# Rescheduled draining step on TensorE and VectorE, with the separate router product removed

A Trainium2 kernel in raw Bass, reviewed for correctness before it was run.

## The reference

~~~python
import numpy as np
import jax
import jax.numpy as jnp
def _softmax(x, axis=-1):
    return jax.nn.softmax(x, axis=axis)
def _gelu(x):
    return jax.nn.gelu(x, approximate=True)
def _silu(x):
    return jax.nn.silu(x)
def _sigmoid(x):
    return jax.nn.sigmoid(x)
def _layernorm(x, axis=-1, eps=1e-05):
    m = jnp.mean(x, axis=axis, keepdims=True)
    v = jnp.var(x, axis=axis, keepdims=True)
    return (x - m) / jnp.sqrt(v + eps)
def _scatter_add(tgt, idx, src, axis=0):
    return tgt.at[idx].add(src)
def _segment_sum(src, seg, n):
    return jax.ops.segment_sum(src, seg, n)
kernel_name = 'mk_lm_tower_d1_tok_ids1024_r4_6319af'
def setup_inputs(seed: int=0):
    np.random.seed(seed)
    _w = jnp.asarray
    def _rec_inputs():
        import jax
        import jax.numpy as jnp
        _rk = jax.random.key(seed)
        x = jax.random.randint(jax.random.fold_in(_rk, 1), (16, 512), 0, 12564, jnp.int32)
        return x
    x = _rec_inputs()
    def _L0_tok_setup():
        import jax, jax.numpy as jnp
        import numpy as np
        VOCAB = 50257
        NUM_DIM = 256
        BATCH = 4
        SEQ = 1024
        key = jax.random.key(seed)
        k_tok, k_w, k_b = jax.random.split(key, 3)
        tokens = jax.random.randint(k_tok, (BATCH, SEQ), 0, VOCAB)
        weight = jax.random.normal(k_w, (NUM_DIM, VOCAB), dtype=jnp.float32) * 0.02
        bias = jax.random.normal(k_b, (NUM_DIM,), dtype=jnp.float32) * 0.02
        return {'tokens': tokens, 'weight': weight, 'bias': bias}
    _L0_tok_all = _L0_tok_setup()
    _L0_tok_in = {k: v for k, v in _L0_tok_all.items() if k in ('weight', 'bias')}
    del _L0_tok_all
    def _L0_attn_setup():
        import jax, jax.numpy as jnp
        import numpy as np
        H = 16
        EPS = 1e-12
        def _l2norm(t):
            n = jnp.sqrt(jnp.sum(t * t, axis=-1, keepdims=True))
            return t / jnp.maximum(n, EPS)
        key = jax.random.key(seed)
        ks = jax.random.split(key, 7)
        B, L, D = (2, 512, 256)
        s = 0.02
        return {'x': jax.random.normal(ks[0], (B, L, D), dtype=jnp.float32), 'Wq': jax.random.normal(ks[1], (D, D), dtype=jnp.float32) * s, 'Wk': jax.random.normal(ks[2], (D, D), dtype=jnp.float32) * s, 'Wv': jax.random.normal(ks[3], (D, D), dtype=jnp.float32) * s, 'Wo': jax.random.normal(ks[4], (D, D), dtype=jnp.float32) * s, 'Wb': jax.random.normal(ks[5], (D, H), dtype=jnp.float32) * s, 'bb': jnp.zeros((H,), dtype=jnp.float32)}
    _L0_attn_all = _L0_attn_setup()
    _L0_attn_in = {k: v for k, v in _L0_attn_all.items() if k in ('Wq', 'Wk', 'Wv', 'Wo', 'Wb', 'bb')}
    del _L0_attn_all
    def _L0_ffn_setup():
        import jax, jax.numpy as jnp
        import numpy as np
        B, S, D = (8, 1024, 256)
        E, R, K = (6, 16, 2)
        key = jax.random.key(seed)
        ks = jax.random.split(key, 9)
        sc = 0.02
        return {'x': jax.random.normal(ks[0], (B, S, D), jnp.float32), 'base_W': jax.random.normal(ks[1], (D, D), jnp.float32) * sc, 'base_b': jax.random.normal(ks[2], (D,), jnp.float32) * sc, 'shared_A': jax.random.normal(ks[3], (R, D), jnp.float32) * sc, 'shared_B': jax.random.normal(ks[4], (D, R), jnp.float32) * sc, 'routed_A': jax.random.normal(ks[5], (E, R, D), jnp.float32) * sc, 'routed_B': jax.random.normal(ks[6], (E, D, R), jnp.float32) * sc, 'router_W': jax.random.normal(ks[7], (E, D), jnp.float32) * sc, 'router_b': jax.random.normal(ks[8], (E,), jnp.float32) * sc}
    _L0_ffn_all = _L0_ffn_setup()
    _L0_ffn_in = {k: v for k, v in _L0_ffn_all.items() if k in ('base_W', 'base_b', 'shared_A', 'shared_B', 'routed_A', 'routed_B', 'router_W', 'router_b')}
    del _L0_ffn_all
    return {'x': x, 'L0_tok_weight': _L0_tok_in['weight'], 'L0_tok_bias': _L0_tok_in['bias'], 'L0_attn_Wq': _L0_attn_in['Wq'], 'L0_attn_Wk': _L0_attn_in['Wk'], 'L0_attn_Wv': _L0_attn_in['Wv'], 'L0_attn_Wo': _L0_attn_in['Wo'], 'L0_attn_Wb': _L0_attn_in['Wb'], 'L0_attn_bb': _L0_attn_in['bb'], 'L0_ffn_base_W': _L0_ffn_in['base_W'], 'L0_ffn_base_b': _L0_ffn_in['base_b'], 'L0_ffn_shared_A': _L0_ffn_in['shared_A'], 'L0_ffn_shared_B': _L0_ffn_in['shared_B'], 'L0_ffn_routed_A': _L0_ffn_in['routed_A'], 'L0_ffn_routed_B': _L0_ffn_in['routed_B'], 'L0_ffn_router_W': _L0_ffn_in['router_W'], 'L0_ffn_router_b': _L0_ffn_in['router_b']}
def reference(x, L0_tok_weight, L0_tok_bias, L0_attn_Wq, L0_attn_Wk, L0_attn_Wv, L0_attn_Wo, L0_attn_Wb, L0_attn_bb, L0_ffn_base_W, L0_ffn_base_b, L0_ffn_shared_A, L0_ffn_shared_B, L0_ffn_routed_A, L0_ffn_routed_B, L0_ffn_router_W, L0_ffn_router_b):
    import jax
    import jax.numpy as jnp
    def _L0_tok_ref(tokens, weight, bias):
        import jax, jax.numpy as jnp
        import numpy as np
        VOCAB = 50257
        NUM_DIM = 256
        BATCH = 4
        SEQ = 1024
        table = weight.T
        return jnp.take(table, tokens, axis=0) + bias
    def _L0_attn_ref(x, Wq, Wk, Wv, Wo, Wb, bb):
        import jax, jax.numpy as jnp
        import numpy as np
        H = 16
        EPS = 1e-12
        def _l2norm(t):
            n = jnp.sqrt(jnp.sum(t * t, axis=-1, keepdims=True))
            return t / jnp.maximum(n, EPS)
        B, L, Dm = x.shape
        Dh = Dm // H
        q = (x @ Wq).reshape(B, L, H, Dh)
        k = (x @ Wk).reshape(B, L, H, Dh)
        v = (x @ Wv).reshape(B, L, H, Dh)
        beta = jax.nn.sigmoid(x @ Wb + bb)
        q = _l2norm(q)
        k = _l2norm(k)
        scores = jnp.einsum('blhd,bthd->bhlt', q, k)
        scores = scores * beta.transpose(0, 2, 1)[:, :, None, :]
        mask = jnp.tril(jnp.ones((L, L), dtype=scores.dtype))
        scores = scores * mask
        out = jnp.einsum('bhlt,bthe->blhe', scores, v).reshape(B, L, Dm)
        return out @ Wo
    def _L0_ffn_ref(x, base_W, base_b, shared_A, shared_B, routed_A, routed_B, router_W, router_b):
        import jax, jax.numpy as jnp
        import numpy as np
        B, S, D = (8, 1024, 256)
        E, R, K = (6, 16, 2)
        base_out = jax.lax.stop_gradient(jnp.einsum('bsi,oi->bso', x, base_W) + base_b)
        shared_out = jnp.einsum('bsr,or->bso', jnp.einsum('bsi,ri->bsr', x, shared_A), shared_B)
        logits = jnp.einsum('bsi,ei->bse', x, router_W) + router_b
        gate = jax.nn.softmax(logits, axis=-1)
        topk_w, topk_i = jax.lax.top_k(gate, K)
        sparse_w = jnp.sum(jax.nn.one_hot(topk_i, E, dtype=gate.dtype) * topk_w[..., None], axis=-2)
        sparse_w = sparse_w / (jnp.sum(sparse_w, axis=-1, keepdims=True) + 1e-06)
        h = jnp.einsum('bsi,eri->bser', x, routed_A)
        routed_outs = jnp.einsum('bser,eor->bseo', h, routed_B)
        routed_out = jnp.einsum('bseo,bse->bso', routed_outs, sparse_w)
        return base_out + shared_out + routed_out
    h = _L0_tok_ref(x, L0_tok_weight, L0_tok_bias)
    h = h + _L0_attn_ref(_layernorm(h, axis=-1), L0_attn_Wq, L0_attn_Wk, L0_attn_Wv, L0_attn_Wo, L0_attn_Wb, L0_attn_bb)
    h = h + _L0_ffn_ref(_layernorm(h, axis=-1), L0_ffn_base_W, L0_ffn_base_b, L0_ffn_shared_A, L0_ffn_shared_B, L0_ffn_routed_A, L0_ffn_routed_B, L0_ffn_router_W, L0_ffn_router_b)
    return h
_drawn_inputs = setup_inputs
def setup_inputs(seed=0):
    import zlib
    import numpy as np
    out = dict(_drawn_inputs(seed))
    spreads = {'L0_attn_bb': (0.0, 0.1)}
    factors = {'L0_ffn_base_b': 5.886,
     'L0_ffn_shared_A': 4.305,
     'L0_ffn_shared_B': 3.906,
     'L0_ffn_routed_A': 6.566,
     'L0_ffn_routed_B': 6.297,
     'L0_ffn_router_W': 8.0,
     'L0_ffn_router_b': 8.0}
    for name, (base, spread) in spreads.items():
        noise = np.random.default_rng([zlib.crc32(name.encode()), seed]).standard_normal(out[name].shape)
        drawn = base * np.exp(spread * noise) if base else spread * noise
        out[name] = jnp.asarray(drawn.astype(out[name].dtype))
    for name, factor in factors.items():
        out[name] = (out[name] * factor).astype(out[name].dtype)
    return out
~~~

## The kernel before

This version passed the check below.

Parts that the change does not touch are left out, as marked.

~~~python
import numpy as np
import concourse.bass as bass
from concourse import mybir
F32 = mybir.dt.float32
BF16 = mybir.dt.bfloat16
F32R = mybir.dt.float32r
U32 = mybir.dt.uint32
ALU = mybir.AluOpType
ACT = mybir.ActivationFunctionType
AX = mybir.AxisListType
P = 128
SEQS = 16
L = 512
T = L // P
D = 256
KH = D // P
H = 16
DH = D // H
HM = H // KH
PAIRS = H // 2
UNITS = 4
UH = H // UNITS
E = 6
R = 16
AR = E * R + R
NR = AR + E
BR = AR + 1
VZ = 48
EPS_LN = 1e-5
EPS_NORM2 = 1e-12 ** 2
LN_SCALE = 65536.0
ROOT_SCALE = 256.0
RANK_EPS = 1e-6
FRONT = ["q0", "q1", "k0", "k1", "v0", "v1", "n0", "v2", "v3", "n1", "t0", "t1", "t2", "t3"]
FRONT_ACT = [u for u in FRONT if u[0] != "n"]
NF, NFA = len(FRONT), len(FRONT_ACT)
GATE_STEPS = 12
KNORM_STEPS = 3
Q_ORDER = {"high": 0, "middle": 1, "low": 2}
K_ORDER = {"high": 2, "middle": 1, "low": 0}
Q_BLOCKS = [(0, 3, 0), (3, 2, 0), (5, 1, 0)]
K_BLOCKS = [(0, 3, 0), (3, 2, 1), (5, 1, 2)]
BLOCKS = 6
PARTS = 3
STACK_INCS = 16 * (len(Q_BLOCKS) + len(K_BLOCKS))
SR = DH * BLOCKS
# ... lines 47 to 77 left out
def build(nc, tokens, table, tok_bias, w_q, w_k, w_vb, bb, w_o, w_base, w_ar, w_b, router_b,
          ident_in, causal_in, headmask_in, order_in, scratch, out):
    from contextlib import ExitStack
    with ExitStack() as ctx:
        def sb(name, shape, dt=F32):
            return ctx.enter_context(nc.sbuf_tensor(name, shape, dt))
        def ps(name, shape):
            return ctx.enter_context(nc.psum_tensor(name, shape, F32))
        def sem(name):
            return ctx.enter_context(nc.semaphore(name))
# ... lines 88 to 148 left out
        yn = sb("yn", [P, T, D])
        yT = sb("yT", [P, KH, L])
        logit = sb("logit", [P, T, E])
        lmax = sb("lmax", [P, T])
        lsub = sb("lsub", [P, T, E])
# ... lines 154 to 164 left out
        front = [ps(f"front{i}", [P, L]) for i in range(2)]
        score = [ps(f"score{i}", [P, UH, P]) for i in range(2)]
        oT = ps("oT", [P, KH, P])
        kv = ps("kv", [P, KH, P])
        tok = ps("tok", [P, D])
        cps = ps("cps", [P, L])
        loaded = sem("loaded")
        idx_loaded = sem("idx_loaded")
# ... lines 173 to 185 left out
        xn_ready = sem("xn_ready")
        yn_ready = sem("yn_ready")
        pad_set = sem("pad_set")
        vz_ready = sem("vz_ready")
        qlow_ready = sem("qlow_ready")
        klow_ready = sem("klow_ready")
        qsq_low_ready = sem("qsq_low_ready")
        x_low_ready = sem("x_low_ready")
        x_turned = sem("x_turned")
        front_ready = sem("front_ready")
        scored = sem("scored")
        oT_ready = sem("oT_ready")
        kv_ready = sem("kv_ready")
        wo_ready = sem("wo_ready")
        cps_ready = sem("cps_ready")
        router_ready = sem("router_ready")
        ffn_ready = sem("ffn_ready")
        front_out = sem("front_out")
        x_out = sem("x_out")
        h_ready = sem("h_ready")
        xn_ready_act = sem("xn_ready_act")
        qmid_ready = sem("qmid_ready")
        kmid_ready = sem("kmid_ready")
        qsq_high_ready = sem("qsq_high_ready")
        ln1_done = sem("ln1_done")
        rstd1_ready = sem("rstd1_ready")
        qln_done = sem("qln_done")
        rq_ready = sem("rq_ready")
        ez_ready = sem("ez_ready")
        kln_done = sem("kln_done")
        rk_ready = sem("rk_ready")
        ln2_done = sem("ln2_done")
        rstd2_ready = sem("rstd2_ready")
        yn_ready_act = sem("yn_ready_act")
        cps_out = sem("cps_out")
        elog_ready = sem("elog_ready")
        vec_set = sem("vec_set")
# ... lines 223 to 237 left out
        h2_ready = sem("h2_ready")
        stats2 = sem("stats2")
        var2_ready = sem("var2_ready")
        nmr2_ready = sem("nmr2_ready")
        gating = sem("gating")
        out_ready = sem("out_ready")
        vec_stood = sem("vec_stood")
        def ffn_bank(a, b, t):
            if a:
                return (tok if t % 2 else cps)[:, 0:D]
            if b:
                return front[t // 2][:, t % 2 * D:(t % 2 + 1) * D]
            return front[t][:, 0:D] if t < 2 else (kv, oT)[t - 2][:].rearrange("p k l -> p (k l)")
        def y_bank(b, k):
            return cps if b or k == 0 else score[0][:].rearrange("p u l -> p (u l)")
        def router_place(b):
            if b:
                return cps[:, 0:T * NR].rearrange("p (t n) -> p t n", n=NR)[:, :, AR:NR]
            return score[1][:].rearrange("p u l -> p (u l)")[:, 0:T * E].rearrange("p (t e) -> p t e", e=E)
        out_t = out.rearrange("(s t p) d -> s p t d", s=SEQS, t=T)
        loads = [(wvb[:], w_vb.rearrange("(k p) m -> p k m", p=P)), (causal[:], causal_in),
                 (headmask[:], headmask_in), (bbeta[:], bb.partition_broadcast(P)),
                 (wo[:], w_o.rearrange("(k p) m -> p k m", p=P)),
                 (wbase[:], w_base.rearrange("(k p) m -> p k m", p=P)),
                 (war[:], w_ar.rearrange("(k p) m -> p k m", p=P)), (wb[:], w_b),
                 (brouter[:], router_b.partition_broadcast(P)),
                 (order[:].rearrange("p i a j -> p (i a j)"), order_in.partition_broadcast(P))]
        LOADED = 16 * len(loads)
        with nc.Block() as block:
            @block.sync
            def _(sp):
                sp.dma_start(idx_all[:], tokens).then_inc(idx_loaded, 16)
                sp.dma_start(bias_tok[:], tok_bias.partition_broadcast(P)).then_inc(bias_loaded, 16)
                sp.dma_start(ident[:], ident_in).then_inc(ident_loaded, 16)
# ... lines 272 to 287 left out
                def run(n, a, b, c):
# ... lines 289 to 291 left out
                    if c:
                        if b:
                            sp.wait_ge(out_ready, c.at(T, T))
                            sp.dma_start(out_t[c.number], h2[c.parity][:]).then_inc(stored, 16)
                        else:
                            for t in range(T):
                                sp.wait_ge(out_ready, c.at(T, t + 1))
# ... lines 299 to 302 left out
            def _(pool):
                def gather(n):
# ... lines 305 to 307 left out
                    for t in range(T):
                        nc.gpsimd.indirect_dma_start(
                            out=rows[:, t, :], out_offset=None, in_=table,
                            in_offset=bass.IndirectOffsetOnAxis(ap=idx[:, t:t + 1], axis=0),
                        ).then_inc(gathered, 16)
# ... lines 313 to 326 left out
                def run(n, a, b, c):
# ... lines 328 to 369 left out
                    if b:
                        pool.wait_ge(nmr2_ready, b.at(1, 1))
                        wait_for(pool, cps_ready, b.at(4, -2))
                        stand(pool, pool_stood)
                        for t in range(T // 2):
# ... lines 375 to 378 left out
            def _(act):
# ... lines 380 to 422 left out
                def take_y(b, c, k):
                    act.wait_ge(cps_ready, c.at(4, k + 1))
                    nc.scalar.activation(yT[:, k, :], y_bank(b, k)[:, 0:L], ACT.Copy).then_inc(cps_out, 1)
                def turned_out(n, k):
                    act.wait_ge(x_turned, n.at(KH, k + 1))
# ... lines 428 to 442 left out
                def run(n, a, b, c):
# ... lines 444 to 478 left out
                    if c:
                        act.wait_ge(cps_ready, c.at(4, 4))
                        nc.scalar.activation(awT[:], cps[0:BR, :], ACT.Copy).then_inc(cps_out, 1)
                    if a:
                        for t in range(1, T):
# ... lines 484 to 502 left out
                    if b:
                        act.wait_ge(nmr2_ready, b.at(1, 1))
                        wait_for(act, cps_ready, b.at(4, -2))
                        for t in range(T // 2, T):
                            nc.scalar.activation(yn[:, t, :], h2[b.parity][:, t, :], ACT.Identity,
# ... lines 508 to 511 left out
            def _(dve):
# ... lines 513 to 519 left out
                def mask(b, t, *units):
                    for u in units:
# ... lines 522 to 524 left out
                        nc.vector.tensor_tensor(
                            probs[:, u, :, :], score[u % 2][:],
                            causal[:].unsqueeze(1).broadcast_to([P, UH, P]), ALU.mult).then_inc(masked, 1)
                def attn_out(b, t):
                    dve.wait_ge(oT_ready, b.at(T, t + 1))
# ... lines 530 to 535 left out
                def state_out(b, t):
                    dve.wait_ge(kv_ready, b.at(T - 1, t + 1))
                    nc.vector.tensor_tensor(state[:], kv[:], headmask[:].unsqueeze(1).broadcast_to([P, KH, P]),
                                            ALU.mult).then_inc(state_ready, 1)
                def residual1(b, t):
                    dve.wait_ge(wo_ready, b.at(T, t + 1))
                    if t == 0:
                        wait_for(dve, stored, b.at(16, -16))
                    nc.vector.tensor_tensor(h2[b.parity][:, t, :], tok[:], h[b.parity][:, t, :],
                                            ALU.add).then_inc(h2_ready, 1)
                    dve.wait_ge(h2_ready, b.at(T, t + 1))
                    nc.vector.bn_stats(st2[:, t, :], h2[b.parity][:, t, :]).then_inc(stats2, 1)
                def residual2(a, b, c, t):
                    dve.wait_ge(ffn_ready, c.at(T, t + 1))
                    y = h2[c.parity][:, t, :]
                    nc.vector.tensor_tensor(y, ffn_bank(a, b, t), y, ALU.add).then_inc(out_ready, 1)
                def clamp_q(a, m):
                    name = f"n{m}"
                    dve.wait_ge(front_ready, a.at(NF, FRONT.index(name) + 1))
                    nc.vector.tensor_scalar(rq[a.parity][:, m, :], front[FRONT.index(name) % 2][:], EPS_NORM2, None,
                                            ALU.max).then_inc(qn2_ready, 1)
                def gate_a(b, c):
                    if b:
                        dve.wait_ge(cps_ready, c.at(4, 3))
                    else:
                        dve.wait_ge(router_ready, 1)
                    nc.vector.tensor_tensor(logit[:], router_place(b), brouter[:].unsqueeze(1).broadcast_to([P, T, E]),
                                            ALU.add).then_inc(gating, 1)
                    dve.wait_ge(gating, c.at(GATE_STEPS, 1))
                    nc.vector.tensor_reduce(lmax[:], logit[:], AX.X, ALU.max).then_inc(gating, 1)
                    dve.wait_ge(gating, c.at(GATE_STEPS, 2))
                    nc.vector.tensor_tensor(lsub[:], logit[:], lmax[:].unsqueeze(2).broadcast_to([P, T, E]),
                                            ALU.subtract).then_inc(gating, 1)
                    for n, op in enumerate((ALU.is_gt, ALU.is_ge)):
                        last = nc.vector.tensor_tensor(
                            above[:, :, :, n, :], logit[:].unsqueeze(2).broadcast_to([P, T, E, E]),
                            logit[:].unsqueeze(3).broadcast_to([P, T, E, E]), op)
                    last.then_inc(gating, 1)
                def gate_rank(c):
                    dve.wait_ge(gating, c.at(GATE_STEPS, 4))
                    nc.vector.tensor_tensor(
                        above[:].rearrange("p t i a j -> p t (i a j)"), above[:].rearrange("p t i a j -> p t (i a j)"),
                        order[:].rearrange("p i a j -> p (i a j)").unsqueeze(1).broadcast_to([P, T, 2 * E * E]),
                        ALU.mult).then_inc(gating, 1)
                    dve.wait_ge(gating, c.at(GATE_STEPS, 5))
                    nc.vector.tensor_reduce(rank[:].rearrange("p t i -> p (t i)"),
                                            above[:].rearrange("p t i a j -> p (t i) (a j)"), AX.X, ALU.add) \
                        .then_inc(gating, 1)
                def gate_b(c):
                    dve.wait_ge(gating, c.at(GATE_STEPS, 6))
                    dve.wait_ge(elog_ready, c.at(1, 1))
                    nc.vector.scalar_tensor_tensor(esel[:], rank[:], 1.5, elog[:], ALU.is_lt, ALU.mult) \
                        .then_inc(gating, 1)
                    nc.vector.tensor_reduce(eall[:], elog[:], AX.X, ALU.add)
                    dve.wait_ge(gating, c.at(GATE_STEPS, 7))
                    nc.vector.tensor_reduce(esum[:], esel[:], AX.X, ALU.add).then_inc(gating, 1)
                    dve.wait_ge(gating, c.at(GATE_STEPS, 8))
                    nc.vector.scalar_tensor_tensor(gden[:], eall[:], RANK_EPS, esum[:], ALU.mult, ALU.add) \
                        .then_inc(gating, 1)
                    dve.wait_ge(gating, c.at(GATE_STEPS, 9))
                    nc.vector.reciprocal(ginv[:], gden[:]).then_inc(gating, 1)
                    dve.wait_ge(gating, c.at(GATE_STEPS, 10))
                    nc.vector.tensor_tensor(gate[:, :, 0:E], esel[:], ginv[:].unsqueeze(2).broadcast_to([P, T, E]),
                                            ALU.mult).then_inc(gating, 1)
                def gate_c(c):
                    dve.wait_ge(gating, c.at(GATE_STEPS, 11))
                    dve.wait_ge(cps_ready, c.at(4, 3))
                    r = cps[:, 0:T * NR].rearrange("p (t n) -> p t n", n=NR)
                    nc.vector.tensor_tensor(
                        aw[:, :, 0:AR].rearrange("p t (e r) -> p t e r", r=R),
                        r[:, :, 0:AR].rearrange("p t (e r) -> p t e r", r=R),
                        gate[:].unsqueeze(3).broadcast_to([P, T, E + 1, R]), ALU.mult).then_inc(gating, 1)
                def knorm_v(a):
                    dve.wait_ge(front_out, a.at(NFA, NFA))
                    nc.vector.tensor_reduce(kn2[:].rearrange("p t (k h) -> p (t k) h", k=KH),
                                            ksq.rearrange("p t (k d h) -> p (t k) h d", k=KH, d=DH), AX.X, ALU.add) \
                        .then_inc(kn2_done, 1)
                    dve.wait_ge(kn2_done, a.at(1, 1))
                    nc.vector.tensor_scalar(kn2c[:], kn2[:], EPS_NORM2, None, ALU.max).then_inc(knorm, 1)
                def beta_of(a):
                    dve.wait_ge(ez_ready, a.at(1, 1))
                    nc.vector.tensor_scalar(ez1[:], ez[:], 1.0, None, ALU.add).then_inc(beta_steps, 1)
                    dve.wait_ge(beta_steps, a.at(2, 1))
                    nc.vector.reciprocal(beta[:], ez1[:]).then_inc(beta_steps, 1)
# ... lines 620 to 643 left out
                    dve.wait_ge(stats2, b.at(T, T))
                    stand(dve, vec_stood)
                    for t in range(T):
                        last = nc.vector.bn_aggr(mv2[:, t, :], st2[:, t, :])
                    last.then_inc(var2_ready, 1)
                def beta_logits(a):
                    dve.wait_ge(front_out, a.at(NFA, FRONT_ACT.index("v3") + 1))
                    nc.vector.tensor_tensor(zb[:], vraw[:, :, D:D + H], bbeta[:].unsqueeze(1).broadcast_to([P, T, H]),
                                            ALU.add).then_inc(knorm, 1)
                def run_draining(b, c):
                    mask(b, 1, 0)
                    attn_out(b, 0)
                    mask(b, 1, 1)
                    state_out(b, 0)
                    mask(b, 1, 2, 3)
                    gate_a(b, c)
                    gate_rank(c)
                    gate_b(c)
                    gate_c(c)
                    mask(b, 2, 0)
                    attn_out(b, 1)
                    state_out(b, 1)
                    mask(b, 2, 1)
                    residual1(b, 0)
                    mask(b, 2, 2, 3)
                    mask(b, 3, 0)
                    attn_out(b, 2)
                    state_out(b, 2)
                    mask(b, 3, 1)
                    residual1(b, 1)
                    mask(b, 3, 2, 3)
                    for t in range(T):
                        residual2(None, b, c, t)
                    residual1(b, 2)
                    attn_out(b, 3)
                    residual1(b, 3)
                    var_2(b)
                    shift(b, mv2, rstd2, rstd2_ready, nmr2, nmr2_ready)
                def run(n, a, b, c):
                    if b and not a:
                        return run_draining(b, c)
                    if a and is_first(a):
                        dve.wait_ge(x_out, KH)
                        nc.vector.tensor_tensor(xT_low[:], xT[:], xT_high[:], ALU.subtract).then_inc(x_low_ready, 1)
                        dve.wait_ge(loaded, LOADED)
                        dve.wait_ge(pool_set, 1)
                        nc.vector.tensor_copy(headmask_r[:], headmask[:]).then_inc(headmask_ready, 1)
                    if a:
                        remainder(a, qT[a.parity], qpart, Q_ORDER["high"], (klow_ready, a.at(1, 0)), qrest_ready,
                                  FRONT_ACT.index("q1") + 1)
                    if b:
                        if is_first(b):
                            mask(b, 0, 0, 1, 2, 3)
                        mask(b, 1, 0)
# ... lines 698 to 701 left out
                    if a:
                        remainder(a, kT, kpart, K_ORDER["high"], (qlow_ready, a.at(1, 1)), krest_ready,
                                  FRONT_ACT.index("k1") + 1)
                    if n:
                        stats_1(n)
                    if b:
                        mask(b, 2, 0)
                        attn_out(b, 1)
                        state_out(b, 1)
                        mask(b, 2, 1, 2, 3)
                    if a:
                        clamp_q(a, 0)
                    if b:
                        residual1(b, 0)
                    if c:
                        gate_a(b, c)
                    if n:
                        shift(n, mv1, rstd1, rstd1_ready, nmr1, nmr1_ready)
                    if c:
                        gate_rank(c)
                    if b:
                        mask(b, 3, 0)
                        attn_out(b, 2)
                        state_out(b, 2)
                        mask(b, 3, 1, 2, 3)
                        residual1(b, 1)
                    if a:
                        clamp_q(a, 1)
                    if c:
                        gate_b(c)
                    if b:
                        attn_out(b, 3)
                    if c:
                        gate_c(c)
                    if b:
                        residual1(b, 2)
# ... lines 738 to 744 left out
                    if c:
                        residual2(a, b, c, 0)
                    if a:
                        knorm_v(a)
                    if c:
                        residual2(a, b, c, 1)
                    if a:
                        beta_of(a)
# ... lines 753 to 757 left out
                    if c:
                        residual2(a, b, c, 2)
                    if a and b:
                        mask(a, 0, 3)
                    if c:
                        residual2(a, b, c, 3)
                steps(dve, run)
            @block.tensor
            def _(pe):
                pe.wait_ge(ident_loaded, 16)
                def front_bank(a, name):
                    u = FRONT.index(name)
                    before = FRONT[u - 2]
                    lap = 0 if u >= 2 else -1
                    if before[0] == "n":
                        wait_for(pe, qn2_ready, a.at(KH, int(before[1]) + 1 + lap * KH))
                    else:
                        wait_for(pe, front_out, a.at(NFA, FRONT_ACT.index(before) + 1 + lap * NFA))
                    return front[u % 2]
                def n_x(n, a, k):
                    if a:
# ... lines 779 to 782 left out
                    for t in range(T):
# ... lines 784 to 787 left out
                        mm = nc.tensor.transpose(front[k][:, t * P:t * P + P], xn[:, t, k * P:k * P + P], ident[:])
                    mm.then_inc(x_turned, 1)
                def a_qk(a, name, w, m):
                    dst = front_bank(a, f"{name}{m}")
# ... lines 792 to 795 left out
                    for i, (w_part, x) in enumerate(products):
                        if i == len(products) - 1:
                            pe.wait_ge(x_low_ready, a.at(1, 1))
                        for k in range(KH):
                            mm = nc.tensor.matmul(dst[:], w[w_part][:, k, m * P:m * P + P], x[:, k, :],
                                                  start=(k == 0 and i == 0),
                                                  stop=(k == KH - 1 and i == len(products) - 1))
                    mm.then_inc(front_ready, 1)
                def a_v(a, t):
                    dst = front_bank(a, f"v{t}")
                    if is_first(a):
                        pe.wait_ge(loaded, LOADED)
                    for k in range(KH):
                        mm = nc.tensor.matmul(dst[:, 0:D + H], xT[:, k, t * P:t * P + P], wvb[:, k, :],
                                              start=(k == 0), stop=(k == KH - 1))
                    mm.then_inc(front_ready, 1)
                def a_norm(a, m):
                    dst = front_bank(a, f"n{m}")
# ... lines 814 to 816 left out
                    for i in range(2):
                        mm = nc.tensor.matmul(dst[:], headmask_r[:], qsq_part[i][:], start=(i == 0), stop=(i == 1))
                    mm.then_inc(front_ready, 1)
                def a_k(n, a, t):
                    dst = front_bank(a, f"t{t}")
# ... lines 822 to 824 left out
                    for m in range(KH):
                        mm = nc.tensor.transpose(dst[:, m * P:m * P + P], kT[:, m, t * P:t * P + P],
                                                 ident[:])
                    mm.then_inc(front_ready, 1)
                def b_scores(b, t, u):
                    if t == 0 and u == 0:
                        pe.wait_ge(stack_landed[b.parity], b.at_half(STACK_INCS, STACK_INCS))
                    wait_for(pe, masked, b.at(T * UNITS, UNITS * t + u - 1))
                    for i in range(UH):
                        m, head = divmod(u * UH + i, HM)
                        mm = nc.tensor.matmul(score[u % 2][:, i, :], ks[b.parity][:, head, m, t * P:t * P + P],
                                              qs[b.parity][:, head, m, t * P:t * P + P], start=True, stop=True)
                    mm.then_inc(scored, 1)
                def b_heads(b, t):
                    pe.wait_ge(vz_ready, b.at(T, t + 1))
                    pe.wait_ge(masked, b.at(T * UNITS, UNITS * (t + 1)))
# ... lines 841 to 843 left out
                    for m in range(KH):
                        if t:
                            nc.tensor.matmul(oT[:, m, :], state[:, m, :], qT[b.parity][:, m, t * P:t * P + P],
                                             start=True, stop=False, skip_group_check=True)
                        for odd in range(2):
                            for g in range(4):
                                head = 2 * g + odd
                                mm = nc.tensor.matmul(
                                    oT[32 * g:32 * g + 32, m, :],
                                    vz[b.parity][:, t, 4 * m + g, DH * odd:DH * odd + 2 * DH],
                                    probs[:, 2 * m + head // UH, head % UH, :],
                                    start=(t == 0 and odd == 0), stop=(odd == 1), skip_group_check=True)
                    mm.then_inc(oT_ready, 1)
                def b_state(b, t):
                    wait_for(pe, state_ready, b.at(T - 1, t))
                    for m in range(KH):
                        mm = nc.tensor.matmul(kv[:, m, :], ktok[:, t, m * P:m * P + P],
                                              v_heads(vz[b.parity], t, 4 * m, 4),
                                              start=(t == 0 and m == 0), stop=(t == T - 2),
                                              skip_group_check=True)
                    mm.then_inc(kv_ready, 1)
                def b_project(b, t):
                    pe.wait_ge(attn_ready, b.at(T, t + 1))
                    if t == 0:
                        wait_for(pe, out_ready, b.at(T, -T))
                    else:
                        pe.wait_ge(h2_ready, b.at(T, t))
                    for m in range(KH):
                        mm = nc.tensor.matmul(tok[:], attnT[t % 2][:, m, :], wo[:, m, :],
                                              start=(m == 0), stop=(m == KH - 1))
                    mm.then_inc(wo_ready, 1)
                def c_y(b, c, k):
                    if k == 0:
                        wait_for(pe, out_ready, c.at(T, 0))
                    elif b:
                        pe.wait_ge(cps_out, c.at(3, 1))
                    for t in range(T):
                        if t < T // 2:
                            pe.wait_ge(yn_ready, c.at(T // 2, t + 1))
                        else:
                            pe.wait_ge(yn_ready_act, c.at(T // 2, t + 1 - T // 2))
                        mm = nc.tensor.transpose(y_bank(b, k)[:, t * P:t * P + P], yn[:, t, k * P:k * P + P], ident[:])
                    mm.then_inc(cps_ready, 1)
                def c_lowrank(c, tiles):
                    pe.wait_ge(cps_out, c.at(3, 2))
                    for t in tiles:
                        for k in range(KH):
                            mm = nc.tensor.matmul(cps[:, t * NR:t * NR + NR], yT[:, k, t * P:t * P + P], war[:, k, :],
                                                  start=(k == 0), stop=(k == KH - 1))
                    if t == T - 1:
                        mm.then_inc(cps_ready, 1)
                def c_turn(c):
                    pe.wait_ge(gating, c.at(GATE_STEPS, GATE_STEPS))
                    for t in range(T):
                        mm = nc.tensor.transpose(cps[0:BR, t * P:t * P + P], aw[:, t, :], ident[:])
                    mm.then_inc(cps_ready, 1)
                def c_router(c):
                    pe.wait_ge(cps_out, c.at(3, 2))
                    for t in range(T):
                        for k in range(KH):
                            mm = nc.tensor.matmul(router_place(None)[:, t, :], yT[:, k, t * P:t * P + P],
                                                  war[:, k, AR:NR], start=(k == 0), stop=(k == KH - 1))
                    mm.then_inc(router_ready, 1)
                def c_base(a, b, c, t):
                    shared = b and not a
                    if a and t == 1:
                        pe.wait_ge(h2_ready, b.at(T, T))
                    elif a and t:
                        pe.wait_ge(out_ready, c.at(T, t - 1))
                    elif shared and t == 0:
                        pe.wait_ge(front_out, b.at(NFA, NFA))
                    for k in range(KH):
                        nc.tensor.matmul(ffn_bank(a, b, t), yT[:, k, t * P:t * P + P], wbase[:, k, :],
                                         start=(k == 0 and not (shared and t % 2)), stop=False,
                                         skip_group_check=bool(shared))
                def c_low(a, b, c, t):
                    pe.wait_ge(cps_out, c.at(3, 3))
                    nc.tensor.matmul(ffn_bank(a, b, t), awT[:, t * P:t * P + P], wb[:], start=False, stop=True,
                                     skip_group_check=bool(b and not a)).then_inc(ffn_ready, 1)
                def c_ffn(a, b, c, t):
                    if t % 2 == 0:
                        pe.wait_ge(cps_out, c.at(3, 3))
                    c_base(a, b, c, t)
                    c_low(a, b, c, t)
                def run_draining(b, c):
                    b_heads(b, 0)
                    b_scores(b, 1, 0)
                    b_scores(b, 1, 1)
                    b_state(b, 0)
                    c_y(b, c, 0)
                    b_scores(b, 1, 2)
                    c_y(b, c, 1)
                    b_scores(b, 1, 3)
                    c_lowrank(c, range(T))
                    b_heads(b, 1)
                    b_state(b, 1)
                    b_scores(b, 2, 0)
                    c_base(None, b, c, 0)
                    b_scores(b, 2, 1)
                    b_project(b, 0)
                    c_turn(c)
                    b_scores(b, 2, 2)
                    c_base(None, b, c, 1)
                    b_scores(b, 2, 3)
                    c_base(None, b, c, 2)
                    c_base(None, b, c, 3)
                    b_heads(b, 2)
                    b_state(b, 2)
                    b_scores(b, 3, 0)
                    c_low(None, b, c, 0)
                    c_low(None, b, c, 1)
                    b_scores(b, 3, 1)
                    b_project(b, 1)
                    b_scores(b, 3, 2)
                    c_low(None, b, c, 2)
                    c_low(None, b, c, 3)
                    b_scores(b, 3, 3)
                    b_project(b, 2)
                    b_heads(b, 3)
                    b_project(b, 3)
                def run_last(c):
                    c_y(None, c, 0)
                    c_y(None, c, 1)
                    c_router(c)
                    c_lowrank(c, range(T))
                    for t in range(T):
                        c_base(None, None, c, t)
                    c_turn(c)
                    for t in range(T):
                        c_low(None, None, c, t)
                def run(n, a, b, c):
                    if b and not a:
                        return run_draining(b, c)
                    if c and not b:
                        return run_last(c)
                    if a:
                        a_qk(a, "q", wq, 0)
                        a_qk(a, "q", wq, 1)
                    if b and is_first(b):
                        a_qk(a, "k", wk, 0)
                        for u in range(UNITS):
                            b_scores(b, 0, u)
                    if b:
                        b_heads(b, 0)
                        b_scores(b, 1, 0)
                    if a and not (b and is_first(b)):
                        a_qk(a, "k", wk, 0)
                    if b:
                        b_scores(b, 1, 1)
                        b_state(b, 0)
                    if c:
# ... lines 995 to 997 left out
                    if b:
                        b_scores(b, 1, 2)
                    if c:
                        c_y(b, c, 1)
                    if b:
                        b_scores(b, 1, 3)
                    if a:
                        a_v(a, 0)
                    if b:
                        b_heads(b, 1)
                        b_state(b, 1)
                        b_scores(b, 2, 0)
                    if c:
                        c_lowrank(c, (0, 1))
                    if b:
                        b_scores(b, 2, 1)
                    if c:
                        c_lowrank(c, (2, 3))
                    if b:
                        b_scores(b, 2, 2)
                        b_project(b, 0)
                    if a:
                        a_v(a, 1)
                    if b:
                        b_scores(b, 2, 3)
                    if a:
                        a_norm(a, 0)
                        a_v(a, 2)
                    if b:
                        b_heads(b, 2)
                        b_state(b, 2)
                        b_scores(b, 3, 0)
                    if b:
                        b_scores(b, 3, 1)
# ... lines 1032 to 1075 left out
def kernel(x, L0_tok_weight, L0_tok_bias, L0_attn_Wq, L0_attn_Wk, L0_attn_Wv, L0_attn_Wo, L0_attn_Wb,
# ... lines 1077 to 1109 left out
    args = [nc.dram_tensor(name, a.shape, U32 if name == "tokens_in" else mybir.dt.from_np(a.dtype),
                           kind="ExternalInput").ap() for name, a in arrays.items()]
    result = nc.dram_tensor("result", (SEQS * L, D), F32, kind="ExternalOutput").ap()
    scratch = nc.dram_tensor("scratch", (2, 2, PARTS, P, KH * L), BF16, kind="Internal").ap()
# ... lines 1114 to 1117 left out
~~~

## The change

The change drops the router-only matmuls that the last step ran into a score bank, so every step reads router logits from the low-rank product in `cps`. It also re-interleaves the draining step, where the last sequence's attention overlaps the previous sequence's FFN. Scores are issued further ahead, gating moves behind the masks as in the steady step, and `c_turn`, the four `c_low` products and the `residual2` calls go to the end. The aim is to keep TensorE from stalling on gating while attention work remains.

~~~diff
--- before.py
+++ after.py
@@ -197,9 +197,8 @@
         oT_ready = sem("oT_ready")
         kv_ready = sem("kv_ready")
         wo_ready = sem("wo_ready")
         cps_ready = sem("cps_ready")
-        router_ready = sem("router_ready")
         ffn_ready = sem("ffn_ready")
         front_out = sem("front_out")
         x_out = sem("x_out")
         h_ready = sem("h_ready")
@@ -249,12 +248,8 @@
                 return front[t // 2][:, t % 2 * D:(t % 2 + 1) * D]
             return front[t][:, 0:D] if t < 2 else (kv, oT)[t - 2][:].rearrange("p k l -> p (k l)")
         def y_bank(b, k):
             return cps if b or k == 0 else score[0][:].rearrange("p u l -> p (u l)")
-        def router_place(b):
-            if b:
-                return cps[:, 0:T * NR].rearrange("p (t n) -> p t n", n=NR)[:, :, AR:NR]
-            return score[1][:].rearrange("p u l -> p (u l)")[:, 0:T * E].rearrange("p (t e) -> p t e", e=E)
         out_t = out.rearrange("(s t p) d -> s p t d", s=SEQS, t=T)
         loads = [(wvb[:], w_vb.rearrange("(k p) m -> p k m", p=P)), (causal[:], causal_in),
                  (headmask[:], headmask_in), (bbeta[:], bb.partition_broadcast(P)),
                  (wo[:], w_o.rearrange("(k p) m -> p k m", p=P)),
@@ -553,14 +548,12 @@
                     name = f"n{m}"
                     dve.wait_ge(front_ready, a.at(NF, FRONT.index(name) + 1))
                     nc.vector.tensor_scalar(rq[a.parity][:, m, :], front[FRONT.index(name) % 2][:], EPS_NORM2, None,
                                             ALU.max).then_inc(qn2_ready, 1)
-                def gate_a(b, c):
-                    if b:
-                        dve.wait_ge(cps_ready, c.at(4, 3))
-                    else:
-                        dve.wait_ge(router_ready, 1)
-                    nc.vector.tensor_tensor(logit[:], router_place(b), brouter[:].unsqueeze(1).broadcast_to([P, T, E]),
+                def gate_a(c):
+                    dve.wait_ge(cps_ready, c.at(4, 3))
+                    r = cps[:, 0:T * NR].rearrange("p (t n) -> p t n", n=NR)
+                    nc.vector.tensor_tensor(logit[:], r[:, :, AR:NR], brouter[:].unsqueeze(1).broadcast_to([P, T, E]),
                                             ALU.add).then_inc(gating, 1)
                     dve.wait_ge(gating, c.at(GATE_STEPS, 1))
                     nc.vector.tensor_reduce(lmax[:], logit[:], AX.X, ALU.max).then_inc(gating, 1)
                     dve.wait_ge(gating, c.at(GATE_STEPS, 2))
@@ -598,9 +591,8 @@
                     nc.vector.tensor_tensor(gate[:, :, 0:E], esel[:], ginv[:].unsqueeze(2).broadcast_to([P, T, E]),
                                             ALU.mult).then_inc(gating, 1)
                 def gate_c(c):
                     dve.wait_ge(gating, c.at(GATE_STEPS, 11))
-                    dve.wait_ge(cps_ready, c.at(4, 3))
                     r = cps[:, 0:T * NR].rearrange("p (t n) -> p t n", n=NR)
                     nc.vector.tensor_tensor(
                         aw[:, :, 0:AR].rearrange("p t (e r) -> p t e r", r=R),
                         r[:, :, 0:AR].rearrange("p t (e r) -> p t e r", r=R),
@@ -655,31 +647,33 @@
                     attn_out(b, 0)
                     mask(b, 1, 1)
                     state_out(b, 0)
                     mask(b, 1, 2, 3)
-                    gate_a(b, c)
-                    gate_rank(c)
-                    gate_b(c)
-                    gate_c(c)
                     mask(b, 2, 0)
                     attn_out(b, 1)
                     state_out(b, 1)
                     mask(b, 2, 1)
                     residual1(b, 0)
                     mask(b, 2, 2, 3)
+                    gate_a(c)
                     mask(b, 3, 0)
                     attn_out(b, 2)
                     state_out(b, 2)
                     mask(b, 3, 1)
                     residual1(b, 1)
                     mask(b, 3, 2, 3)
-                    for t in range(T):
-                        residual2(None, b, c, t)
+                    gate_rank(c)
                     residual1(b, 2)
                     attn_out(b, 3)
+                    gate_b(c)
+                    gate_c(c)
                     residual1(b, 3)
                     var_2(b)
+                    residual2(None, b, c, 0)
+                    residual2(None, b, c, 1)
                     shift(b, mv2, rstd2, rstd2_ready, nmr2, nmr2_ready)
+                    residual2(None, b, c, 2)
+                    residual2(None, b, c, 3)
                 def run(n, a, b, c):
                     if b and not a:
                         return run_draining(b, c)
                     if a and is_first(a):
@@ -713,9 +707,9 @@
                         clamp_q(a, 0)
                     if b:
                         residual1(b, 0)
                     if c:
-                        gate_a(b, c)
+                        gate_a(c)
                     if n:
                         shift(n, mv1, rstd1, rstd1_ready, nmr1, nmr1_ready)
                     if c:
                         gate_rank(c)
@@ -896,15 +890,8 @@
                     pe.wait_ge(gating, c.at(GATE_STEPS, GATE_STEPS))
                     for t in range(T):
                         mm = nc.tensor.transpose(cps[0:BR, t * P:t * P + P], aw[:, t, :], ident[:])
                     mm.then_inc(cps_ready, 1)
-                def c_router(c):
-                    pe.wait_ge(cps_out, c.at(3, 2))
-                    for t in range(T):
-                        for k in range(KH):
-                            mm = nc.tensor.matmul(router_place(None)[:, t, :], yT[:, k, t * P:t * P + P],
-                                                  war[:, k, AR:NR], start=(k == 0), stop=(k == KH - 1))
-                    mm.then_inc(router_ready, 1)
                 def c_base(a, b, c, t):
                     shared = b and not a
                     if a and t == 1:
                         pe.wait_ge(h2_ready, b.at(T, T))
@@ -925,47 +912,45 @@
                         pe.wait_ge(cps_out, c.at(3, 3))
                     c_base(a, b, c, t)
                     c_low(a, b, c, t)
                 def run_draining(b, c):
-                    b_heads(b, 0)
                     b_scores(b, 1, 0)
                     b_scores(b, 1, 1)
+                    b_heads(b, 0)
                     b_state(b, 0)
                     c_y(b, c, 0)
                     b_scores(b, 1, 2)
                     c_y(b, c, 1)
                     b_scores(b, 1, 3)
-                    c_lowrank(c, range(T))
+                    b_scores(b, 2, 0)
+                    c_lowrank(c, (0, 1))
                     b_heads(b, 1)
                     b_state(b, 1)
-                    b_scores(b, 2, 0)
+                    b_scores(b, 2, 1)
+                    c_lowrank(c, (2, 3))
+                    b_project(b, 0)
+                    b_scores(b, 2, 2)
                     c_base(None, b, c, 0)
-                    b_scores(b, 2, 1)
-                    b_project(b, 0)
-                    c_turn(c)
-                    b_scores(b, 2, 2)
+                    b_scores(b, 2, 3)
+                    b_scores(b, 3, 0)
                     c_base(None, b, c, 1)
-                    b_scores(b, 2, 3)
-                    c_base(None, b, c, 2)
-                    c_base(None, b, c, 3)
                     b_heads(b, 2)
                     b_state(b, 2)
-                    b_scores(b, 3, 0)
-                    c_low(None, b, c, 0)
-                    c_low(None, b, c, 1)
                     b_scores(b, 3, 1)
                     b_project(b, 1)
                     b_scores(b, 3, 2)
-                    c_low(None, b, c, 2)
-                    c_low(None, b, c, 3)
+                    c_base(None, b, c, 2)
                     b_scores(b, 3, 3)
                     b_project(b, 2)
                     b_heads(b, 3)
+                    c_base(None, b, c, 3)
                     b_project(b, 3)
+                    c_turn(c)
+                    for t in range(T):
+                        c_low(None, b, c, t)
                 def run_last(c):
                     c_y(None, c, 0)
                     c_y(None, c, 1)
-                    c_router(c)
                     c_lowrank(c, range(T))
                     for t in range(T):
                         c_base(None, None, c, t)
                     c_turn(c)
~~~

## The check

The check is the build for the chip, then a run in the instruction-level simulator with its race detector on. The run must end, and the outputs must be finite and agree with the reference within bounds. The ways it can end:

A. it passes
B. a data race: two accesses to the same memory (SBUF, PSUM or DRAM) that nothing orders, a PSUM bank conflict among them
C. a semaphore race: a wait that different increments can meet, or an increment or clear that is not ordered with a wait and can change what the wait sees
D. deadlock or hang: instructions wait on each other for ever, whether the build finds the cycle, the simulator stops, or the run times out
E. NaN or inf turns up in an output or on the way
F. wrong values: finite, but they differ from the reference by more than the check allows
G. a read of memory that was never written or still holds another tile's data, or an access out of bounds
H. the build refuses the kernel: no space, an operand or instruction that the hardware rules do not allow, or a check of the builder such as low-precision accumulation
I. the chip stops the program with an error

## The review, before the run

**Router path.** `gate_a(c)` waits `cps_ready` at `c.at(4, 3)`. The four increments per sequence are `c_y` 0, `c_y` 1, the t = 3 part of `c_lowrank`, and `c_turn`. The split `(0, 1)`, `(2, 3)` therefore still gives one increment. `gate_c` lost its own wait, but the same engine passed it in `gate_a`. `c_turn` overwrites `cps` only after gating 12, so both reads of `cps` are finished. In `run_last`, `c_lowrank` waits `cps_out` at `c.at(3, 2)`, after both `take_y` copies. Safe.

**Deadlock, draining step (counts relative to b).**
- Scores (1,0) and (1,1) need masked 3 and 4, both from the previous step. `b_heads(b, 0)` may follow them.
- Scores (1,2), (1,3) and (2,0) need masked 5, 6 and 7, which are masks (1,0), (1,1) and (1,2). `b_heads(b, 1)` needs 8. Mask (2,0) comes after that on VectorE.
- Scores (2,1) to (3,0) need 8 to 11. `b_heads(b, 2)` needs 12, which is mask (2,3), placed before `gate_a`.
- Scores (3,1) to (3,3) need 12 to 14. `b_project(b, 2)` needs `h2_ready` 2, from `residual1(b, 1)`. `b_heads(b, 3)` needs 16. `b_project(b, 3)` needs `residual1(b, 2)`, which precedes `attn_out(b, 3)`.
- `c_turn` needs `gate_c`, which precedes `residual1(b, 3)`. `residual2` then needs `c_low`, which needs ScalarE's `awT` copy.

No cycle appears. `gate_a` sits after the t = 2 masks and `residual1(b, 0)`, as in the steady step, so ScalarE's `elog` order is already proven there.

**SBUF reuse.** `state_out(b, t)` waits `kv_ready`, and `b_state` follows `b_heads` of the same t, so `state` is not overwritten under a reader. `yT` and `awT` are rewritten only after a later `c_y` or `c_turn`, both behind the old readers in TensorE order. The `yn` writers wait `cps_ready` at `b.at(4, -2)`. Safe.

**Accumulation flags.** With a absent and b present, tiles 0 and 1 share `front[0]`, and tiles 2 and 3 share `front[1]`. `start` is set only for even t at k = 0. The odd tile finds its columns' written-bits clear and overwrites. `c_low` accumulates with `start=False`. Base products still run 0, 1, 2, 3, with nothing else writing `front`. The values are right.

**Bank sharing between TensorE and VectorE: the least trusted place.** The draining tail on TensorE is now `for t in range(T): c_low(None, b, c, t)`. The only wait in `c_low` is `pe.wait_ge(cps_out, c.at(3, 3))`, already met at t = 1. On VectorE, `residual2(None, b, c, 0)` waits `ffn_ready` at `c.at(T, 1)`, which is `c_low` 0 alone. It then reads `front[0][:, 0:D]` while `c_low` 1 may be writing `front[0][:, D:2 * D]`.

The columns differ, but 512 fp32 columns make one 2 KiB bank, and all partitions are touched. The Trainium skill's "PSUM — Partial Sum Buffer" page says that a TensorE write and a VectorE read in one bank and quadrant collide even on disjoint columns.

In the old schedule all four `c_low` preceded `b_scores(b, 3, 3)`. VectorE ran mask (3,3) before any `residual2`, so its `scored` wait covered every `c_low`. The new order puts every score before the `c_low` loop and loses that edge.

No other edge replaces it. `residual1(b, 3)` waits `wo_ready` from `b_project(b, 3)`, which precedes the loop. `var_2` waits only on VectorE statistics. `residual2` 2 against `c_low` 3 on `front[1]` has the same gap, since nothing visible in `shift` reports `c_low` 3.

Overlap is also likely in time. VectorE has only `residual1(b, 3)` and `var_2` to do while TensorE turns four tiles and ScalarE copies 512 columns. It probably waits on `ffn_ready` and starts as `c_low` 1 streams.

The other layouts are safe. The steady step alternates `cps` and `tok` with an `out_ready` wait, and `run_last` uses four separate banks.

A 0.12, B 0.79, C 0.02, D 0.03, E 0.01, F 0.01, G 0.01, H 0.01, I 0.00

Forecast: B.

## The result

The version failed with a data race.

~~~text
PsumBankConflict: PSUM bank conflict (core 0): DVE READ(front0) and the earlier PE WRITE(front0) both use PSUM bank 0, partitions 0-31, and nothing orders them: the earlier instruction is PE instruction #3678 and engine DVE is only synchronized with PE instructions through #3677. Two engines may not access one 2048-byte PSUM bank within the same 32-partition quadrant at the same time, reads included and whether or not their bytes overlap (here partitions 0-127 on PE and 0-127 on DVE): the bank is one single-ported RAM per partition and the hardware does not arbitrate. On trn2 the NEFF runs to completion and NRT reports TRAINIUM_NC_ERROR_TYPE_PSUM_COLLISION (NRT_EXEC_COMPLETED_WITH_ERR, code 1004), a colliding read can return corrupted data and a colliding Activation or DVE write is mostly dropped; measured for every pairing of a PE write, an Activation read or write and a DVE read or write in one block, clean across quadrants and across banks. Order the two with a semaphore wait, or put them on different banks. (neuron-cc's scheduler fences such pairs, in a pass concourse does not run; Tile serializes the accesses to each PSUM bank.)
Prior Instruction I-4788 :  PE Matmult wait:S[cps_out]>=45 out=[dt.float32@front0_set+256:[[512, 128], [1, 256]]] in=[dt.float32@wb_set:[[256, 113], [1, 256]], dt.float32@awT_set+128:[[512, 113], [1, 128]]] start_tensor_calc=False stop_tensor_calc=True tile_size=(128, 128) tile_position=(0, 0)  update:S[ffn_ready]++1
Current Instruction I-2545 : DVE TensorTensor wait:S[ffn_ready]>=57 out=[dt.float32@h2_0_set:[[1024, 128], [1, 256]]] in=[dt.float32@front0_set:[[512, 128], [1, 256]], dt.float32@h2_0_set:[[1024, 128], [1, 256]]] op=AluOpType.add  update:S[out_ready]++1
~~~

## The repair

A later version passed the same check. Against the failing version:

~~~diff
--- before.py
+++ after.py
@@ -535,19 +535,22 @@
                 def residual1(b, t):
                     dve.wait_ge(wo_ready, b.at(T, t + 1))
                     if t == 0:
                         wait_for(dve, stored, b.at(16, -16))
                     nc.vector.tensor_tensor(h2[b.parity][:, t, :], tok[:], h[b.parity][:, t, :],
                                             ALU.add).then_inc(h2_ready, 1)
                     dve.wait_ge(h2_ready, b.at(T, t + 1))
                     nc.vector.bn_stats(st2[:, t, :], h2[b.parity][:, t, :]).then_inc(stats2, 1)
                 def residual2(a, b, c, t):
-                    dve.wait_ge(ffn_ready, c.at(T, t + 1))
+                    if b and not a:
+                        dve.wait_ge(ffn_ready, c.at(T, (t | 1) + 1))
+                    else:
+                        dve.wait_ge(ffn_ready, c.at(T, t + 1))
                     y = h2[c.parity][:, t, :]
                     nc.vector.tensor_tensor(y, ffn_bank(a, b, t), y, ALU.add).then_inc(out_ready, 1)
                 def clamp_q(a, m):
                     name = f"n{m}"
                     dve.wait_ge(front_ready, a.at(NF, FRONT.index(name) + 1))
                     nc.vector.tensor_scalar(rq[a.parity][:, m, :], front[FRONT.index(name) % 2][:], EPS_NORM2, None,
                                             ALU.max).then_inc(qn2_ready, 1)
                 def gate_a(c):
                     dve.wait_ge(cps_ready, c.at(4, 3))
~~~

## Why

**The fault.** In the draining step, two FFN tiles share one PSUM bank. `ffn_bank` returns `front[t // 2][:, t % 2 * D:(t % 2 + 1) * D]` when b is present and a is not. Tiles 0 and 1 are therefore the two 256-column halves of `front[0]`, and tiles 2 and 3 the halves of `front[1]`. A half has its own columns, but within each 32-partition quadrant the bank is one unit for engine conflicts, and both halves span all partitions.

The change put the low-rank products at the very end of TensorE's `run_draining`: `for t in range(T): c_low(None, b, c, t)`. On VectorE, `residual2` waited only for its own tile: `dve.wait_ge(ffn_ready, c.at(T, t + 1))`.

**The message, counted out.** VectorE's wait is `S[ffn_ready]>=57`. With four increments per sequence, 57 = 14 × 4 + 1, so c is sequence 14 and the reader is `residual2` for t = 0. Its destination `h2_0_set` agrees, since 14 has parity 0.

TensorE's wait `S[cps_out]>=45` is 14 × 3 + 3, which is `c.at(3, 3)` in `c_low`. Its output `front0_set+256` and input `awT_set+128` are those of t = 1. So `c_low` for t = 0 raises `ffn_ready` to 57, VectorE may start reading columns 0 to 255, and the next matmul writes columns 256 to 511 of that bank. VectorE is synchronized through #3677, and the writer is #3678.

**Why the earlier order passed.** There all four `c_low` calls stood before `b_scores(b, 3, 3)` on TensorE, and VectorE ran `mask(b, 3, 2, 3)` before its first `residual2`. A mask consumes the score product, so VectorE had already followed every `c_low`. The wait inside `mask` is in lines left out, but the passing run agrees with it. For `front[0]` the `wo_ready` wait of `residual1(b, 1)` gave the same order, since `b_project(b, 1)` followed `c_low` 1. The change put `c_low` after the last score and the last `b_project` and removed these incidental edges. `residual1(b, 3)` cannot replace them, because its `wo_ready` comes from `b_project(b, 3)`, before the loop.

**The repair.** The lines that cure it are `if b and not a:` with `dve.wait_ge(ffn_ready, c.at(T, (t | 1) + 1))`. For t = 0, 1, 2, 3 the offsets become 2, 2, 4, 4. Tile 0 now waits for 58, after `c_low` 1, and tile 2 waits for 60, after `c_low` 3. Tiles 1 and 3 wait as before.

The increment sits on the writing matmul, so this is a real order and does not merely satisfy the checker. After 58 TensorE writes only `front[1]` in this loop. The last step's first `c_y` waits `out_ready` at `c.at(T, 0)`, which is 60, so all four reads are done before the next base products reach `front`. No `c_low` waits for `residual2`, so the longer wait closes no cycle. The `else` branch keeps the old wait for the other steps: the steady step reuses `cps` and `tok` in turn, behind `out_ready` waits, and the last step gives each tile its own tensor. The repair changes nothing else, and the reordered schedule and the dropped router product stay.

**What is not settled.** The run stopped at `front0`. The same gap between `residual2` 2 and `c_low` 3 on `front[1]` follows from the code but was not reported. `shift`, which now stands before `residual2` 2, is left out, although nothing shown makes it wait for `c_low` 3. A repair of tile 0 alone was not run.

## On a chip

Yes, whenever the two accesses overlap in time. The Trainium skill's "PSUM — Partial Sum Buffer" page says that a TensorE write and a VectorE read in one bank and quadrant raise a collision error even on disjoint columns, and that the read can return wrong data, which here would enter the output rows of sequence 14. The tool message says the same; no chip run of this kernel is shown.

## The review in hindsight

The review was right, down to the pair of instructions. The deciding step was to take `ffn_bank`'s pairing of tiles into one bank and ask what `ffn_ready` at `c.at(T, 1)` proves: "`c_low` 0 alone". It then found an edge that the old order had supplied, "all four `c_low` preceded `b_scores(b, 3, 3)`", and checked that `residual1(b, 3)` and `var_2` do not replace it.

It also foresaw the second pair on `front[1]`, which the repair covers as well.

One statement was firmer than its support: that VectorE's "`scored` wait covered every `c_low`" rests on a line of `mask` that is left out. The inference holds, since a mask must follow its score and the old version passed.

## What to carry to other kernels

When a schedule is reordered, list for each PSUM bank every pair of accesses by different engines, and find the wait that orders each pair in the new order. A wait that served another purpose may have been what ordered a pair, as the score and projection waits were here. When two output tiles share a bank and quadrant, check that the read of the first is ordered with the write of the second, one way or the other, because disjoint columns do not keep a TensorE write and a VectorE read apart.
